# A change to a kernel

A Trainium2 kernel in raw Bass. Each change is traced through the code before it is run; then its result is given, and at the end why.

## The inputs

From the reference program:

~~~python
kernel_name = 'mk_recurrent_d1_jaxref_r8_1e2448'
~~~

The reference program's inputs, by name, type and shape:

~~~text
L0_attn_hidden_states: float32 [2, 512, 512]
L0_attn_in_proj_w: float32 [18560, 512]
L0_attn_conv_w: float32 [10240, 1, 4]
L0_attn_conv_b: float32 [10240]
L0_attn_dt_bias: float32 [128]
L0_attn_D: float32 [128]
L0_attn_norm_w: float32 [8192]
L0_attn_out_proj_w: float32 [512, 8192]
L0_ffn_w1: int32 [5504, 64]
L0_ffn_s1: float32 [11008]
L0_ffn_w2: int32 [5504, 64]
L0_ffn_s2: float32 [11008]
L0_ffn_w3: int32 [5504, 64]
L0_ffn_s3: float32 [11008]
~~~

## The kernel

This version passes the check below. Parts that the changes do not touch are left out, as marked.

~~~python
from contextlib import ExitStack
import concourse.bass as bass
from concourse import mybir
ALU = mybir.AluOpType
ACT = mybir.ActivationFunctionType
F32 = mybir.dt.float32
R32 = mybir.dt.float32r
I32 = mybir.dt.int32
P = 128
SEQS, SEQ, DIM = 2, 512, 512
KT = DIM // P
HEADS, HD = 128, 64
GROUPS, CHUNK = 8, 128
INTER = HEADS * HD
# ... lines 15 to 17 left out
NC = SEQ // CHUNK
TT = SEQS * SEQ // P
CONVS = GCH // P + 2
TILES = GCH // P
BODIES = SEQS * GROUPS
NQ = 4
Q_DT, Q_DEC, Q_CS, Q_CD = range(NQ)
# ... lines 25 to 36 left out
class Body:
    def __init__(self, n, seq, group):
        self.n, self.seq, self.group = n, seq, group
    def plus(self, d):
        m = self.seq + d
        if m == self.seq:
            return self
        return Body(self.n + d, m % SEQS, self.group + m // SEQS if m // SEQS else self.group)
    def exists(self):
        return not isinstance(self.n, int) or 0 <= self.n < BODIES
# ... lines 47 to 68 left out
def by_blocks(t):
    return paired(t) and t % 2 == 1 and t >= TILES - 1
def blocks_before(t):
    return sum(1 for u in range(t) if by_blocks(u))
def group_exists(group):
    return not isinstance(group, int) or 0 <= group < GROUPS
def gate_piece(body, k):
    if body.seq == 1 and k >= 2:
        group, pos = body.group + 1, k - 2
    elif body.seq == 0 and k < 2:
# ... lines 79 to 82 left out
def out_piece(body, k):
    return [(body.group, k)] if body.seq == 0 and body.exists() else []
def bc_piece(body, k):
    nx = body.plus(1)
    first = 3 if nx.seq else 2
# ... lines 88 to 94 left out
def by_head(ap):
    return ap.rearrange("p (c j d) -> p c j d", j=2, d=HD)
def per_token(hp, q, k, chunks):
    return (hp[:, q, k, :].rearrange("p (j c) -> p c j", j=2)[:, 0:chunks, :].unsqueeze(3)
            .broadcast_to((P, chunks, 2, HD)))
def build(nc, x, w_conv, w_gate, w_out, w_dt, conv_p, norm_p, head_p, consts, w1q, w1s, w3q, w3s,
# ... lines 101 to 108 left out
    with ExitStack() as ctx:
        def sem(name):
            return ctx.enter_context(nc.semaphore(name))
# ... lines 112 to 143 left out
        hp = [alloc(main, f"hp{h}", [NQ, TILES, 2 * NC]) for h in range(2)]
# ... lines 145 to 173 left out
        xdt = [alloc(main, "xdt0", [NC * P]), xdt1]
# ... lines 175 to 193 left out
        small_in = sem("small_in")
        wdt_in = sem("wdt_in")
        bn_done = sem("bn_done")
        lnr_done = sem("lnr_done")
        xn_done = sem("xn_done")
        xnt_done = sem("xnt_done")
        xnhi_done = sem("xnhi_done")
        xnlo_done = sem("xnlo_done")
        wdt_s = sem("wdt_s")
        wdtlo_s = sem("wdtlo_s")
        dtp_done = sem("dtp_done")
        pick_done = sem("pick_done")
        dmm_done = sem("dmm_done")
        dc_done = sem("dc_done")
        pa = sem("pa")
        pd = sem("pd")
        dt_done, wg_done = sem("dt_done"), sem("wg_done")
        qt_tr = sem("qt_tr")
        qt_ev = sem("qt_ev")
        cs_out = [sem(f"cs_out{b}") for b in range(SEQS)]
        e_out = [sem(f"e_out{b}") for b in range(SEQS)]
        hp0_ev = sem("hp0_ev")
        hp_out = sem("hp_out")
        init_p = sem("init_p")
        rawx_in = [sem(f"rawx_in{i}") for i in range(2)]
        rawb_in = sem("rawb_in")
        rawg_in = sem("rawg_in")
        gate0_in = [sem(f"gate0_in{i}") for i in range(4)]
        rawo_in = sem("rawo_in")
        hp_in = [sem(f"hp_in{i}") for i in range(2)]
        row_in = [sem(f"row_in{i}") for i in range(LM_BUFS)]
        ec_in = [sem(f"ec_in{i}") for i in range(2)]
        whi_x, whi_b, whi_g, whi_o = sem("whi_x"), sem("whi_b"), sem("whi_g"), sem("whi_o")
        ws_o = sem("ws_o")
        wlo_x, wlo_b, wlo_g, wlo_o = sem("wlo_x"), sem("wlo_b"), sem("wlo_g"), sem("wlo_o")
        xp_done, bp_done = sem("xp_done"), sem("bp_done")
        tap0_x, tap0_b = sem("tap0_x"), sem("tap0_b")
        taps_x, taps_b = sem("taps_x"), sem("taps_b")
        xs_done, bs_done = sem("xs_done"), sem("bs_done")
        gate_done = sem("gate_done")
        gev_done = sem("gev_done")
        gs_done = sem("gs_done")
        gm_mm, gm_done = sem("gm_mm"), sem("gm_done")
        bt_mm, bt_done = sem("bt_mm"), sem("bt_done")
# ... lines 238 to 243 stand in the diff
        yd_done, yo_done = sem("yd_done"), sem("yo_done")
        st_mm, st0_done, st1_done, st_done = sem("st_mm"), sem("st0_done"), sem("st1_done"), sem("st_done")
        y1_done, t0_done, add_done, yg_done = sem("y1_done"), sem("t0_done"), sem("add_done"), sem("yg_done")
        hi_done, lo_done, sq_done, sqa_done = sem("hi_done"), sem("lo_done"), sem("sq_done"), sem("sqa_done")
        o_done = sem("o_done")
        zero_done = sem("zero_done")
        acc_done = sem("acc_done")
        mamba_out = sem("mamba_out")
        q_in = [[sem(f"q_in{i}{k}") for k in range(Q_BUFS[i])] for i in range(3)]
        sh_in = sem("sh_in")
        nib_done = [sem(f"nib_done{i}") for i in range(3)]
        val_done = [sem(f"val_done{i}") for i in range(3)]
        fhi_done = [sem(f"fhi_done{i}") for i in range(3)]
        flo_done = [sem(f"flo_done{i}") for i in range(3)]
        up_done = sem("up_done")
        fs_done = sem("fs_done")
        fm_done = sem("fm_done")
        hhi_done = sem("hhi_done")
        hlo_done = sem("hlo_done")
        dn_done = sem("dn_done")
        g_done = sem("g_done")
        r1_done = sem("r1_done")
        r2_done = sem("r2_done")
        s_in = [sem(f"s_in{i}") for i in range(2)]
        o_out = [sem(f"o_out{i}") for i in range(2)]
        def sums(body):
            return ps_x if body.is_number(BODIES - 1) else ps_g
        half = [slice(NC * b, NC * (b + 1)) for b in range(SEQS)]
        def token_steps(eng, b):
            eng.wait_ge(pa, (N_SOFT + N_EXPS) * b + N_SOFT)
            eng.wait_ge(pd, N_PD * b + 1)
            eng.tensor_tensor(qt[Q_DT][:, half[b], :], qt[Q_DT][:, half[b], :], ecs[:, half[b], :],
                              ALU.add).then_inc(dt_done, 1)
            eng.wait_ge(dt_done, 3 * b + 1)
            eng.tensor_scalar(qt[Q_DT][:, half[b], :], qt[Q_DT][:, half[b], :], DT_MIN, DT_MAX, ALU.max,
                              ALU.min).then_inc(dt_done, 1)
            eng.wait_ge(dt_done, 3 * b + 2)
            eng.tensor_scalar(qt[Q_CD][:, half[b], :], qt[Q_DT][:, half[b], :], heads[:, 2:3], None,
                              ALU.mult).then_inc(dt_done, 1)
        block = ctx.enter_context(nc.Block())
        N_SOFT = 3
        N_EXPS = NC + 1
        N_PD = 1 + NC
        def gate_raw_tile(group, pos):
# ... lines 288 to 293 left out
        def bc_tile(body, i):
            return b_t[:, :] if i == 0 else c_t[:, body.seq, :]
        def bc_raw(body):
            if body.n == 0:
                return lm[3][:, 0:NC, :].rearrange("p c l -> p (c l)")
            return raw_g[:, :] if body.seq else raw_o[:, :]
# ... lines 300 to 303 left out
        def wait_hp(eng, body):
            if body.n == 0:
                eng.wait_ge(hp0_ev, NQ)
            else:
                eng.wait_ge(hp_in[body.seq], 16 * (body.group + body.seq))
# ... lines 309 to 313 left out
        def _(sp):
            for t in range(NC):
                sp.dma_start(x_in[:, t, :], x_t[t]).then_inc(x_in_s[t], 16)
            def load_hp(body):
                wait(sp, st_done, TILES * (body.n - 1))
                sp.dma_start(hp[body.seq][:, :, :, :], hp_d[body.seq, :, :, body.group]).then_inc(hp_in[body.seq], 16)
            def load_rows(body, k):
                bd, kr = at(body, k, 3)
                if bd.exists():
# ... lines 323 to 328 left out
                    sp.dma_start(lm[m % LM_BUFS][:, :, :].rearrange("p (j c) l -> p j (c l)", j=2),
                                 cs_d[bd.seq, GH * bd.group + 2 * kr:GH * bd.group + 2 * kr + 2, :]
                                 .partition_broadcast(P)).then_inc(row_in[m % LM_BUFS], 16)
            def blocks_out(t):
                if by_blocks(t):
                    sp.wait_ge(blk_done, blocks_before(t) + 1)
                    wait(sp, xtok_in, 16 * BLK * blocks_before(t))
                    sp.dma_start(xb_d.rearrange("g i c b j -> (g i) (c b j)"), z[:, 1, :]).then_inc(xb_out, 16)
            def tokens_in(t):
                if by_blocks(t):
                    sp.wait_ge(xb_out, 16 * (blocks_before(t) + 1))
                    sp.wait_ge(yd_done, t - 1)
                    for b in range(BLK):
                        sp.dma_start(xdt[1][32 * b:32 * b + 32, :].rearrange("i (c g j) -> i c g j", c=NC, g=BLK),
                                     xb_d[:, :, :, b].rearrange("g i c j -> i c g j")).then_inc(xtok_in, 16)
            def step(body, k):
# ... lines 345 to 356 left out
                if bd.exists():
# ... lines 358 to 360 left out
                    for j in range(2):
                        sp.dma_start(ec[ke % 2][HD * j:HD * j + HD, :],
                                     e_d[bd.seq, GH * bd.group + 2 * ke + j, CHUNK:SEQ].partition_broadcast(HD)
# ... lines 364 to 378 left out
                for nb, i in bc_piece(body, k + 1):
                    wait(sp, wlo_b, 2 * nb.n + i)
                    if nb.seq:
# ... lines 382 to 445 left out
                load_up(m, k, rows)
                load_down(m - 1, P)
            over_tiles(sp, load_q, 2)
            load_down(MT, MREST)
            for t in range(TT):
                if t == 0:
                    sp.wait_ge(hlo_done, 2 * (MT + 1))
                    sp.wait_ge(mamba_out, 16 * SEQS)
                wait(sp, r2_done, t - 1)
                wait(sp, o_out[t % 2], 16 * (t // 2))
                sp.dma_start(fa[:, t % 2, :], mamba_d[t]).then_inc(s_in[t % 2], 16)
                sp.dma_start(q_s[t % 2][0][:, :], x_t[t]).then_inc(s_in[t % 2], 16)
                if t:
                    store_out(sp, t - 1)
            store_out(sp, TT - 1)
            for k in range(2):
                sp.wait_ge(o_out[k], 16 * (TT // 2 + k))
        @block.tensor
        def _(pe):
            def fp32_chunks(dst, lhs, rhs, chunks):
                for c in chunks:
                    mm = pe.matmul(dst[:, c * P:(c + 1) * P], lhs(c), rhs(c), start=True, stop=True)
                return mm
            def project_bc(bd, i):
                pe.wait_ge(wlo_b, 2 * bd.n + i + 1)
                t = slice(bd.seq * SEQ, (bd.seq + 1) * SEQ)
                split_mm(pe, ps_g[:, :], [
                    (conv_hi[2][:, q, :], conv_lo[2][:, q, :], xn_hi[:, q, t], xn_lo[:, q, t])
                    for q in range(KT)]).then_inc(bp_done, 1)
            def y_off(body, k):
                n = TILES * body.n + k
                pv, kp = at(body, k, -1)
                if pv.exists():
                    pe.wait_ge(st_done, n)
                    pe.wait_ge(y1_done, n - 1 if paired(n) and k % 2 else n)
                    fp32_chunks(ps_y, lambda c: state[:, c - 1, :], lambda c: c_t[:, pv.seq, c * P:(c + 1) * P],
                                range(1, NC)).then_inc(yo_done, 1)
            def conv(body, k):
                bd, kx = at(body, k, 3)
                if bd.exists():
                    m = TILES * bd.n + kx
                    pe.wait_ge(wlo_x, m + 1)
                    wait(pe, taps_x, 3 * m)
                    t = slice(bd.seq * SEQ, (bd.seq + 1) * SEQ)
                    split_mm(pe, ps_a[:, :], [
# ... lines 491 to 497 stand in the diff
                        mm = pe.matmul(dst[HD * j:HD * j + HD, c * P:(c + 1) * P],
                                       xdt[n % 2][:, c * P + HD * j:c * P + HD * j + HD],
                                       lm[n % LM_BUFS][:, NC * j + c, :], start=True, stop=True)
                mm.then_inc(yd_done, 1)
            def two_diags(body, k):
                n = TILES * body.n + k
                pe.wait_ge(t0_done, n)
                diag(n - 1, ps_y)
                if by_blocks(n):
                    pe.wait_ge(st_done, n)
                else:
                    pe.wait_ge(xw_done, n + 1)
                diag(n, ps_x)
            def y_diag(body, k):
                n = TILES * body.n + k
                if body.exists():
                    if n == 0:
                        pe.wait_ge(pa, N_SOFT + N_EXPS + 1)
                        pe.wait_ge(pd, N_PD + 1)
                    wait(pe, t0_done, n)
                    diag(n, ps_y)
                    state_mm(body, k)
            def state_mm(body, k):
                n = TILES * body.n + k
                if body.exists():
                    pe.wait_ge(xw_done, n + 1)
                    if paired(n) and k % 2:
                        pe.wait_ge(y1_done, n + 1)
                    if k == 0:
                        pe.wait_ge(bt_done, body.n + 1)
                    fp32_chunks(ps_x, lambda c: b_tok[:, c, :], lambda c: xw[:, c * P:(c + 1) * P], range(NC - 1)
                                ).then_inc(st_mm, 1)
            def gate_mm(body, k):
                nx = body.plus(1)
                bd, kg = at(body, k, 2)
                if bd.exists():
                    m = TILES * bd.n + kg
                    pe.wait_ge(wlo_g, 8 * bd.group + 4 * (kg // 4) + 4)
                    wait(pe, gev_done, m)
                    if k == 0:
                        pe.wait_ge(bt_done, body.n + 1)
                    if k == 1 and body.exists():
                        wait(pe, rs_done, body.n)
                    if k in (4, 5) and nx.exists():
# ... lines 542 to 544 left out
                    t = slice(bd.seq * SEQ, (bd.seq + 1) * SEQ)
                    o = slice(kg % 4 * P, kg % 4 * P + P)
# ... lines 547 to 549 left out
            def out_mm(body, k):
                n = TILES * body.n + k
                po, ko = at(body, k, -2)
                if po.exists():
# ... lines 554 to 557 left out
                    for c in range(NC):
                        if ko == 0:
                            wait(pe, acc_done, NC * (po.n - 1) + c + 1)
                        o = slice(c * P, (c + 1) * P)
# ... lines 562 to 567 left out
            def extra(body, k):
# ... lines 569 to 574 left out
                if k == 6 and nx.exists():
# ... lines 576 to 578 left out
                    fp32_chunks(ps_g, lambda c: b_t[:, c * P:(c + 1) * P],
                                lambda c: c_t[:, nx.seq, c * P:(c + 1) * P], range(NC)).then_inc(gm_mm, 1)
# ... lines 581 to 586 left out
            def sum_squares(body, k):
                before = body.plus(-1)
                if k == 0 and before.exists():
# ... lines 590 to 603 left out
                    else:
                        pe.wait_ge(sqa_done, (TILES - 1) * BODIES - 1)
                        pe.wait_ge(sq_done, TILES * BODIES)
                        for c in range(NC):
                            o = slice(c * P, (c + 1) * P)
# ... lines 609 to 611 left out
            def turn_x(body, k):
                n = TILES * body.n + k
                bd, k1 = at(body, k, 1)
                if bd.exists() and not by_blocks(n + 1):
# ... lines 616 to 669 left out
            def steps_dt(b, dst):
                t = slice(b * SEQ, (b + 1) * SEQ)
# ... lines 672 to 702 left out
            for j in range(2):
                mm = pe.matmul(ps_x[:, HD * j:HD * j + HD], d_row[:, :], pick[:, j, :], start=True, stop=True)
# ... lines 705 to 724 left out
            def up(m, k, rows, b, i, last=1):
                t = slice(b * SEQ, (b + 1) * SEQ)
# ... lines 727 to 743 left out
            for t in range(TT):
# ... lines 745 to 748 left out
                for h in col_parts(t):
                    dst = bank[4 + t % 4] if h.start == 0 else bank[0]
                    for m, r in enumerate(rows):
# ... lines 752 to 754 left out
                        o = slice(t * P, (t + 1) * P)
# ... lines 756 to 760 left out
        def _(act):
            def round_x(body, k):
                bd, kx = at(body, k, 4)
                if bd.exists():
# ... lines 765 to 767 left out
                    act.activation(conv_hi[kx % 2][:, :, :], raw_x[:, kx % 2, :].rearrange("p (k j) -> p k j", k=KT),
                                   ACT.Copy).then_inc(whi_x, 1)
            def raw_bc(body, k):
                nx = body.plus(1)
                if k in (4, 5) and nx.exists():
# ... lines 773 to 778 left out
                    pos = BC_POS[i]
                    act.activation(bc_tile(nx, i), ps_g[:, :], ACT.Identity, scale=cw_all[:, nx.group, pos, 3:4],
                                   bias=cw_all[:, nx.group, pos, 4:5]).then_inc(tap0_b, 1)
            def round_bc(body, k):
                for bd, i in bc_piece(body, k):
                    act.wait_ge(rawb_in, 16 * (2 * bd.n + i + 1))
                    wait(act, bp_done, 2 * bd.n + i)
                    act.activation(conv_hi[2][:, :, :], bc_raw(bd).rearrange("p (k j) -> p k j", k=KT),
                                   ACT.Copy).then_inc(whi_b, 1)
            def round_gate(body, k):
                for group, pos in gate_piece(body, k):
                    wait_gate_piece(act, group, pos)
                    wait(act, gate_done, 2 * TILES * (group - 1) + TILES + (4 if pos < 4 else 8))
                    act.activation(gate_hi[pos // 4][:, pos % 4, :], raw_g[:, :], ACT.Copy).then_inc(whi_g, 1)
            def round_out(body, k):
                for group, pos in out_piece(body, k):
                    act.wait_ge(rawo_in, 16 * (TILES * group + pos + 1))
                    if body.is_number(0) and pos == 0:
                        act.wait_ge(xnt_done, TT)
                    if body.is_number(0) and pos == 4:
                        for b in range(SEQS):
                            act.wait_ge(cs_out[b], 16)
                            act.wait_ge(e_out[b], 16)
                        act.wait_ge(qt_tr, NQ * SEQS)
                    wait(act, o_done, 2 * TILES * (group - 1) + TILES + pos + 1)
                    if body.is_number(0) and pos == 0:
                        act.wait_ge(small_in, 16 * 4)
                    act.activation(raw_o[:, :], raw_o[:, :], ACT.Copy, scale=nw_all[:, group, pos:pos + 1]
                                   ).then_inc(ws_o, 1)
                    act.wait_ge(ws_o, TILES * group + pos + 1)
                    act.activation(wout_hi[pos // 4][:, pos % 4, :], raw_o[:, :], ACT.Copy).then_inc(whi_o, 1)
            def weights(body, k):
                round_x(body, k)
                raw_bc(body, k)
                round_bc(body, k)
                round_gate(body, k)
                round_out(body, k)
            def work_a(body, k):
                bd, k1 = at(body, k, 1)
                if bd.exists():
                    m = TILES * bd.n + k1
                    if k1 == 0:
                        wait_hp(act, bd)
                    act.wait_ge(min_done, m + 1)
                    for u in range(2 * NC):
# ... lines 824 to 829 stand in the diff
                act.activation(gate[:, kg % 4, :], gate[:, kg % 4, :], ACT.Silu).then_inc(gs_done, 1)
            def silu_x(bd, kx):
                m = TILES * bd.n + kx
                act.wait_ge(taps_x, 3 * m + 3)
                wait(act, y1_done, m - 3)
                act.activation(xt[:, kx % 4, :], z[:, kx % 2, :], ACT.Silu).then_inc(xs_done, 1)
            def gate_raw(body, k):
                bd, kg = at(body, k, 2)
                if bd.exists():
                    m = TILES * bd.n + kg
                    act.wait_ge(gate_done, m + 1)
                    wait(act, yg_done, m - 3)
                    if (m - 4) % TILES:
                        wait(act, sqa_done, (TILES - 1) * ((m - 4) // TILES) + (m - 4) % TILES)
                    act.activation(gate[:, kg % 4, :], gate_bank(body, k)[:, :], ACT.Copy).then_inc(gev_done, 1)
            def silu_bc(nx, i):
                act.wait_ge(taps_b, 3 * (2 * nx.n + i) + 3)
                act.activation(bc_tile(nx, i), bc_tile(nx, i), ACT.Silu).then_inc(bs_done, 1)
            def raw_x_conv(body, k):
                bd, kx = at(body, k, 3)
                if bd.exists():
                    m = TILES * bd.n + kx
                    pos = X_POS[kx]
                    act.wait_ge(xp_done, m + 1)
                    wait(act, xs_done, m - 1)
                    if by_blocks(m - 2):
                        act.wait_ge(xb_out, 16 * (blocks_before(m - 2) + 1))
                    act.activation(z[:, kx % 2, :], ps_a[:, :], ACT.Identity, scale=cw_all[:, bd.group, pos, 3:4],
                                   bias=cw_all[:, bd.group, pos, 4:5]).then_inc(tap0_x, 1)
            def silus(body, k):
                nx = body.plus(1)
                for d in range(2):
                    bd, kg = at(body, k, d)
                    if bd.exists():
                        silu_gate(bd, kg)
                bd, kx = at(body, k, 2)
                if bd.exists():
                    silu_x(bd, kx)
                if k in (4, 6) and nx.exists():
                    silu_bc(nx, k // 2 - 2)
            def late_silu(body, k):
                bd, kx = at(body, k, 3)
                if bd.exists():
                    silu_x(bd, kx)
            def work_b(body, k):
                raw_x_conv(body, k)
                rest(body, k)
            def rest(body, k):
                n = TILES * body.n + k
                if k % 2 == 0:
                    silus(body, k)
                pv, kp = at(body, k, -1)
                gate_first = paired(n) and k % 2
                if gate_first:
                    gate_raw(body, k)
                if pv.exists():
                    act.wait_ge(yg_done, n)
                    wait(act, o_done, n - 2)
                    act.activation(y_hi[:, kp % 2, :], yt[:, kp % 2, :], ACT.Copy).then_inc(hi_done, 1)
                    if kp == 0:
                        wait(act, ss_mm, pv.n)
                        wait(act, sqa_done, (TILES - 1) * pv.n)
                    if pv.is_number(0) and kp == 0:
                        act.wait_ge(pa, 2 * N_SOFT + N_EXPS)
                    act.activation(sq_tile(kp), yt[:, kp % 2, :], ACT.Square, scale=GCH ** -0.5).then_inc(sq_done, 1)
                if not gate_first:
                    gate_raw(body, k)
                if k % 2 == 0:
# ... lines 898 to 903 stand in the diff
                for t in range(NC * b, NC * b + NC):
                    act.wait_ge(xnt_done, t + 1)
                    act.activation(xn_hi[:, :, t * P:(t + 1) * P],
                                   bank[4 + t % 4][:, :].rearrange("p (k j) -> p k j", k=KT), ACT.Copy
                                   ).then_inc(xnhi_done, 1)
            def softplus(b, src):
                soft_exp(b, src)
                soft_ln(b)
            def soft_exp(b, src):
                n_pa = (N_SOFT + N_EXPS) * b
                if b == 0:
                    act.wait_ge(small_in, 16 * 4)
                act.wait_ge(dtp_done, b + 1)
                act.activation(qt[Q_DEC][:, half[b], :].rearrange("p c l -> p (c l)"), src[:, :],
                               ACT.Abs, bias=heads[:, 0:1]).then_inc(pa, 1)
                act.wait_ge(pa, n_pa + 1)
                act.activation(soft[:, half[b], :], qt[Q_DEC][:, half[b], :], ACT.Exp, scale=-1.0).then_inc(pa, 1)
            def soft_ln(b):
                act.wait_ge(pa, (N_SOFT + N_EXPS) * b + 2)
                act.activation(ecs[:, half[b], :], soft[:, half[b], :], ACT.Ln, bias=1.0).then_inc(pa, 1)
            def send_sums(b):
                act.wait_ge(pd, N_PD * (b + 1))
                act.dma_start(cs_d[b].rearrange("h (c l) -> h c l", c=NC), qt[Q_CS][:, half[b], :]).then_inc(cs_out[b], 16)
            def decays(b):
                act.activation(ecs[:, half[b], :], qt[Q_CS][:, half[b], :], ACT.Exp).then_inc(pa, 1)
                for c in range(NC * b, NC * b + NC):
                    act.activation(qt[Q_DEC][:, c, :], qt[Q_CS][:, c, :], ACT.Exp, bias=qt[Q_CS][:, c, CHUNK - 1:CHUNK],
                                   scale=-1.0).then_inc(pa, 1)
                act.wait_ge(pa, (N_SOFT + N_EXPS) * b + N_SOFT + 1)
                act.dma_start(e_d[b].rearrange("h (c l) -> h c l", c=NC), ecs[:, half[b], :]).then_inc(e_out[b], 16)
            def stage_hp(b):
                if b:
                    act.wait_ge(hp_out, 16 * b)
                for q in (Q_CS, Q_CD):
                    act.wait_ge(qt_tr, NQ * b + q + 1)
                    act.activation(stage[:, q, :, :, :].rearrange("p g k (j c) -> p c (g k) j", c=NC),
                                   qt_bank[q][:, :].rearrange("p (c u j) -> p c u j", c=NC, j=2),
                                   ACT.Copy, scale=-1.0 if q == Q_CS else 1.0).then_inc(qt_ev, 1)
            def first_hp():
                for q in range(NQ):
                    act.wait_ge(qt_tr, q + 1)
                    act.activation(hp[0][:, q, :, :].rearrange("p k (j c) -> p c k j", c=NC),
                                   qt_bank[q][:, :].rearrange("p (c g k j) -> p g c k j", c=NC, g=GROUPS, j=2)[:, 0],
                                   ACT.Copy, scale=-1.0 if q == Q_CS else 1.0).then_inc(hp0_ev, 1)
            act.dma_start(ident[:, :], consts[0]).then_inc(ident_in, 16)
# ... lines 949 to 954 left out
            act.activation(wdt_hi[:, :, :], wdt_raw[:, :, :], ACT.Copy).then_inc(wdt_s, 1)
# ... lines 956 to 968 left out
            for j in range(2):
                o = slice(HD * j, HD * j + HD)
                act.activation(dc_all[o, :, :], ps_x[o, o].rearrange("p (g k) -> p g k", g=GROUPS), ACT.Copy
                               ).then_inc(dc_done, 1)
            raw_bc(FILL, 5)
            silu_bc(Body(0, 0, 0), 0)
            raw_x_conv(FILL, 6)
            first_hp()
            silu_bc(Body(0, 0, 0), 1)
            silu_x(Body(0, 0, 0), 0)
            silu_x(Body(0, 0, 0), 1)
            gate_raw(FILL, 6)
            round_x(FILL, 7)
            work_a(FILL, 7)
            raw_x_conv(FILL, 7)
            gate_raw(FILL, 7)
            stage_hp(0)
            soft_exp(1, ps_y)
            def send_hp(k):
                for b in range(SEQS):
                    if k == 2 * b + 1:
                        act.wait_ge(qt_ev, NQ * (b + 1))
                        act.dma_start(hp_d[b], stage[:, :, :, :, :]).then_inc(hp_out, 16)
            def first_steps(body, k):
                if k in (1, 2):
                    raw_x_conv(body, k)
                    round_x(body, k)
                if k == 2:
                    send_sums(1)
                    decays(1)
                if k == 3:
                    stage_hp(1)
                else:
                    work_a(body, k)
                if k in (0, 3):
                    raw_x_conv(body, k)
                    round_x(body, k)
                if k == 0:
                    soft_ln(1)
                if k == 3:
                    work_a(body, k)
                round_bc(body, k)
                round_gate(body, k)
                round_out(body, k)
                rest(body, k)
                send_hp(k)
            def step(body, k):
                if body.n == 0 and k < 4:
                    first_steps(body, k)
                else:
                    work_a(body, k)
                    weights(body, k)
                    work_b(body, k)
            def unpack(m, k, h, rows, parts):
                for i in parts:
                    act.wait_ge(val_done[i], m + 1)
                    if i < 2:
                        wait(act, up_done, 2 * m - 2)
                        act.activation(up_hi[i][k][:, :, 0:rows],
                                       up_cols(q_s[i][k % Q_BUFS[i]], rows),
                                       ACT.Copy).then_inc(fhi_done[i], 1)
                    else:
                        act.activation(w2_hi[0:rows, m, :], q_s[i][0][0:rows, :], ACT.Copy).then_inc(fhi_done[i], 1)
            def ahead(s):
                if s == 5:
                    act.wait_ge(bs_done, 2 * BODIES)
                    act.wait_ge(wlo_g, 8 * GROUPS)
                    act.wait_ge(wlo_o, TILES * GROUPS)
                if s in (5, 6):
                    unpack(0, 0, 0, P, UP[s - 5:s - 4])
            def drain(k):
                if k == 1:
                    unpack(1, 1, 0, P, UP)
            over_bodies(act, step, ahead, drain=drain)
            act.wait_ge(acc_done, NC * BODIES)
            unpack(0, 0, 0, P, DOWN)
            def silus_up(m, k, rows):
                for b in range(SEQS):
                    act.wait_ge(up_done, 2 * m + b + 1)
                    wait(act, fm_done, 2 * m + b - 1)
                    act.activation(fa[0:rows, b, :], bank[4 * k + 2 * b][0:rows, :], ACT.Silu).then_inc(fs_done, 1)
            def hidden(m, k, rows):
                for b in range(SEQS):
                    act.wait_ge(fm_done, 2 * m + b + 1)
                    act.activation(h_hi[0:rows, m, b * SEQ:(b + 1) * SEQ], fh[0:rows, b, :],
                                   ACT.Copy).then_inc(hhi_done, 1)
            staggered(act, unpack, hidden, silus_up)
            for t in range(TT):
                for i, h in enumerate(col_parts(t)):
                    act.wait_ge(dn_done, t + i + 1)
                    if t == 0:
                        act.wait_ge(hlo_done, 2 * (MT + 1))
                    wait(act, o_out[t % 2], 16 * (t // 2))
                    src = bank[4 + t % 4] if i == 0 else bank[0]
                    act.activation(fh[:, t % 2, h], src[:, h], ACT.Silu).then_inc(g_done, 1)
            act.wait_ge(r2_done, TT + 1)
            act.dma_start(out_t[TT - 1][:, DIM // 2:DIM], fh[:, (TT - 1) % 2, DIM // 2:DIM]).then_inc(o_out[(TT - 1) % 2], 16)
        @block.vector
        def _(dve):
            def taps(bd, pos, dst, src, ready, done, i):
                dve.wait_ge(ready, i + 1)
                for d in range(1, 4):
                    if d > 1:
                        dve.wait_ge(done, 3 * i + d - 1)
                    dve.scalar_tensor_tensor(dst[:, d:SEQ], src[:, 0:SEQ - d], cw_all[:, bd.group, pos, 3 - d:4 - d],
                                             dst[:, d:SEQ], ALU.mult, ALU.add).then_inc(done, 1)
            def mask_gm(body, k):
                n = TILES * body.n + k
                nx = body.plus(1)
                if k == 7 and nx.exists():
                    dve.wait_ge(gm_mm, nx.n + 1)
                    wait(dve, sc_done, n + 1)
                    dve.tensor_tensor(gm[:, :, :], ps_g[:, :].rearrange("p (c l) -> p c l", c=NC),
                                      mask[:, :].unsqueeze(1).broadcast_to((P, NC, CHUNK)), ALU.mult
                                      ).then_inc(gm_done, 1)
            def smallest(body, k):
                bd, kr = at(body, k, 2)
                if bd.exists():
                    m = TILES * bd.n + kr
                    if kr == 0:
                        wait_hp(dve, bd)
                    dve.wait_ge(row_in[m % LM_BUFS], 16 * (m // LM_BUFS + 1))
                    dve.scalar_tensor_tensor(lm[m % LM_BUFS][:, :, :],
                                             hp[bd.seq][:, Q_CS, kr, :].unsqueeze(2).broadcast_to((P, 2 * NC, CHUNK)),
                                             -1.0, lm[m % LM_BUFS][:, :, :], ALU.mult, ALU.min).then_inc(min_done, 1)
            def scores(body, k):
                bd, k1 = at(body, k, 1)
                if bd.exists():
                    m = TILES * bd.n + k1
                    dve.wait_ge(exp_done, m + 1)
                    if k1 == 0:
                        dve.wait_ge(gm_done, bd.n + 1)
                    lm_c = lm[m % LM_BUFS][:, :, :].rearrange("p (j c) l -> p j (c l)", j=2)
                    dve.scalar_tensor_tensor(lm_c, lm_c, 1.0, gm[:, :, :].rearrange("p c l -> p (c l)").unsqueeze(1)
                                             .broadcast_to((P, 2, SEQ)), ALU.mult, ALU.mult).then_inc(sc_done, 1)
            def step(body, k):
                n = TILES * body.n + k
                nx = body.plus(1)
                pv, kp = at(body, k, -1)
                before = body.plus(-1)
                def sums_by_token():
                    dve.wait_ge(ss_mm, before.n + 1)
                    wait(dve, rv_done, before.n)
                    if body.exists():
                        dve.tensor_reduce(tok_sum[:, :], sums(before)[:, :].rearrange("p (c j) -> p c j", c=NC),
                                          mybir.AxisListType.X, ALU.add).then_inc(red_done, 1)
                        dve.wait_ge(red_done, before.n + 1)
                    dve.tensor_scalar(rstd_sum[:, :], tok_sum[:, :] if body.exists() else sums(before)[:, 0:NC], EPS,
                                      None, ALU.add).then_inc(rs_done, 1)
                def decayed():
                    dve.wait_ge(yo_done, n)
                    dve.wait_ge(ec_in[kp % 2], 32 * (TILES // 2 * pv.n + kp // 2 + 1))
                    dve.tensor_tensor(ec[kp % 2][:, :], ps_y[:, P:NC * P], ec[kp % 2][:, :], ALU.mult
# ... lines 1122 to 1138 stand in the diff
                            wait_hp(dve, body)
                        wait(dve, yd_done, n - 1)
                        dve.tensor_tensor(by_head(xdt[n % 2][:, :]), by_head(ps_x[:, :]),
                                          per_token(hp[body.seq], Q_DT, k, NC), ALU.mult).then_inc(xdt_done, 1)
# ... lines 1143 to 1149 stand in the diff
                    dve.transpose(z[:, 1, :], xt[:, (k + 2) % 4, :]).then_inc(blk_done, 1)
                if k == 1 and before.exists() and body.exists():
                    sums_by_token()
                if k == 0 and body.exists():
                    dve.wait_ge(bt_mm, body.n + 1)
                    wait(dve, st_mm, n)
                    dve.tensor_copy(b_tok[:, :, :], ps_g[:, :].rearrange("p (c n) -> p c n", c=NC)
                                    ).then_inc(bt_done, 1)
                mask_gm(body, k)
                if k in (4, 5) and nx.exists():
                    taps(nx, BC_POS[k - 4], bc_tile(nx, k - 4), ps_g, tap0_b, taps_b, 2 * nx.n + k - 4)
                if k == 2 and before.exists():
                    dve.wait_ge(rv_done, before.n + 1)
                    dve.wait_ge(o_done, TILES * (before.n + 1))
                    dve.wait_ge(zero_done, 1)
                    wait(dve, acc_done, NC * before.n)
                    for c in range(NC):
                        t = NC * before.seq + c
                        dve.scalar_tensor_tensor(acc[:, t, :], ps_o[c][:, :], rstd[:, c:c + 1], acc[:, t, :],
                                                 ALU.mult, ALU.add).then_inc(acc_done, 1)
                if n == 1:
                    token_steps(dve, 1)
                elif n == 2:
                    smallest(body, 1)
                elif n == 3:
                    stage_hp(1)
                    smallest(body, 2)
                    smallest(body, 3)
                else:
                    smallest(body, k)
                crowded = (k == 2 and before.exists()) or (k in (4, 5) and nx.exists()) or n in (1, 2, 3)
                crowded = crowded or by_blocks(n)
                if not crowded:
                    scores(body, k)
                def inner(ky, src):
                    m = TILES * body.n + ky
                    dve.wait_ge(yd_done, m + 1)
                    wait(dve, lo_done, m - 1)
                    wait(dve, sq_done, m - 1)
                    dve.scalar_tensor_tensor(yt[:, ky % 2, :], xt[:, ky % 4, :], dc_all[:, body.group, ky:ky + 1],
                                             src[:, :], ALU.mult, ALU.add).then_inc(y1_done, 1)
                def taps_x_conv():
                    bd, kx = at(body, k, 3)
                    if bd.exists():
                        taps(bd, X_POS[kx], z[:, kx % 2, :], ps_a, tap0_x, taps_x, TILES * bd.n + kx)
# ... lines 1195 to 1200 left out
                if body.exists():
# ... lines 1202 to 1204 left out
                    for c in range(1, NC - 1):
                        dve.wait_ge((st0_done, st1_done)[c - 1], n + 1 if c == 1 else 2 * n + 2)
                        for j in range(2):
                            o = slice(HD * j, HD * j + HD)
                            ins = dve.scalar_tensor_tensor(
                                state[:, c, o], state[:, c - 1, o], hp[body.seq][:, Q_CD, k, NC * j + c:NC * j + c + 1],
                                ps_x[:, c * P + HD * j:c * P + HD * j + HD], ALU.mult, ALU.add)
# ... lines 1212 to 1229 left out
            def norm(g):
                dve.wait_ge(lnr_done, 2 * g + 2)
                for t in range(*LN_TILES[g]):
                    dve.tensor_scalar(x_in[:, t, :], x_in[:, t, :], mv[:, t, 0:1], ln_r[:, t:t + 1], ALU.subtract,
                                      ALU.mult).then_inc(xn_done, 1)
            def low_xn(b):
                for t in range(NC * b, NC * b + NC):
                    dve.wait_ge(xnhi_done, t + 1)
                    o = slice(t * P, (t + 1) * P)
                    dve.tensor_tensor(xn_lo[:, :, o], bank[4 + t % 4][:, :].rearrange("p (k j) -> p k j", k=KT),
                                      xn_hi[:, :, o].bitcast(F32), ALU.subtract).then_inc(xnlo_done, 1)
            def relu_dt(b, src):
                dve.wait_ge(pa, (N_SOFT + N_EXPS) * b + 1)
                dve.tensor_scalar(qt[Q_DT][:, half[b], :].rearrange("p c l -> p (c l)"), src[:, :],
                                  heads[:, 0:1], 0.0, ALU.add, ALU.max).then_inc(pd, 1)
            def cumulate(b):
                dve.wait_ge(dt_done, 3 * (b + 1))
                for c in range(NC * b, NC * b + NC):
                    dve.tensor_tensor_scan(qt[Q_CS][:, c, :], ones[:, :], qt[Q_CD][:, c, :], 0.0, ALU.mult,
                                           ALU.add).then_inc(pd, 1)
            def stage_hp(b):
                if b:
                    dve.wait_ge(hp_out, 16 * b)
                for q in (Q_DT, Q_DEC):
# ... lines 1254 to 1295 left out
            def unpack(m, k, h, rows, parts):
                for i in parts:
                    if isinstance(m, int) and m == 0:
                        dve.wait_ge(sh_in, 16)
                    if i < 2:
# ... lines 1301 to 1306 left out
                        dve.scalar_tensor_tensor(sc, q, 1.0, sc, ALU.mult, ALU.mult).then_inc(val_done[i], 1)
                    else:
# ... lines 1309 to 1314 left out
                        dve.scalar_tensor_tensor(q_s[i][0][0:rows, :], q_raw[i][0][0:rows, :], 1.0,
                                                 q_s[i][0][0:rows, :], ALU.mult, ALU.mult).then_inc(val_done[i], 1)
# ... lines 1317 to 1324 left out
            def hidden(m, k, rows):
                for b in range(SEQS):
                    dve.wait_ge(fs_done, 2 * m + b + 1)
                    wait(dve, hlo_done, 2 * m + b - 1)
                    dve.tensor_tensor(fh[0:rows, b, :], bank[4 * k + 2 * b + 1][0:rows, :], fa[0:rows, b, :],
                                      ALU.mult).then_inc(fm_done, 1)
            staggered(dve, unpack, hidden)
            for t in range(TT):
                for i, h in enumerate(col_parts(t)):
                    dve.wait_ge(g_done, t + i + 1)
                    dve.wait_ge(s_in[t % 2], 32 * (t // 2 + 1))
                    dve.tensor_tensor(fh[:, t % 2, h], fh[:, t % 2, h], fa[:, t % 2, h], ALU.mult).then_inc(r1_done, 1)
                    dve.wait_ge(r1_done, t + i + 1)
                    dve.scalar_tensor_tensor(fh[:, t % 2, h], fh[:, t % 2, h], 1.0, q_s[t % 2][0][:, h], ALU.mult,
                                             ALU.add).then_inc(r2_done, 1)
        @block.gpsimd
        def _(pool):
            pool.memset(neg_half[:, :], -0.5).then_inc(init_p, 1)
            pool.memset(one[:, :], 1.0).then_inc(init_p, 1)
            def deviation(g):
                t = slice(*LN_TILES[g])
# ... lines 1346 to 1351 left out
            def weigh(b):
                pool.wait_ge(pa, (N_SOFT + N_EXPS) * (b + 1))
                pool.wait_ge(pd, N_PD * (b + 1))
                pool.tensor_tensor(qt[Q_DEC][:, half[b], :], qt[Q_DEC][:, half[b], :], qt[Q_DT][:, half[b], :],
                                   ALU.mult).then_inc(wg_done, 1)
# ... lines 1357 to 1379 left out
            def step(body, k):
                n = TILES * body.n + k
                pv, kp = at(body, k, -1)
# ... lines 1383 to 1388 left out
                def gated():
# ... lines 1390 to 1395 left out
                    pool.tensor_tensor(yt[:, kp % 2, :], yt[:, kp % 2, :], gate[:, kp % 4, :], ALU.mult
                                       ).then_inc(yg_done, 1)
                def sum_sq():
                    pool.wait_ge(sq_done, n)
                    wait(pool, sqa_done, (TILES - 1) * pv.n + kp - 1)
                    pool.tensor_tensor(sq_sum[:, :], sq_sum[:, :], sq_tile(kp), ALU.add).then_inc(sqa_done, 1)
                if pv.exists() and not chain_late:
# ... lines 1403 to 1430 left out
                if low_first and pv.exists():
                    low_y(body, k)
                if pv.exists() and kp > 0 and body.exists() and not (paired(n) and k == 0):
                    sum_sq()
                if pv.exists() and not low_first:
# ... lines 1436 to 1475 left out
            def hidden(m, k, rows):
                for b in range(SEQS):
                    t = slice(b * SEQ, (b + 1) * SEQ)
# ... lines 1479 to 1491 left out
def col_parts(t):
    return [slice(0, DIM // 2), slice(DIM // 2, DIM)] if t == TT - 1 else [slice(0, DIM)]
# ... lines 1494 to 1564 left out
~~~

## The check

Each version is built for the chip and then run in the instruction-level simulator with its race detector on. The run must end, and the outputs must be finite and agree with the reference within bounds. A version can fail by a data race, a semaphore race, a deadlock, NaN or inf, wrong values, a read of memory that it has not written, or a refusal by the build. The simulator fills memory that was never written with NaN and refuses most reads of bytes that still belong to an earlier tile.

## Change 1, to the kernel above

~~~diff
--- before.py
+++ after.py
@@ -238,6 +238,7 @@
         ss_mm, rs_done, rv_done = sem("ss_mm"), sem("rs_done"), sem("rv_done")
         red_done = sem("red_done")
         tx_done = sem("tx_done")
+        xdt_act = sem("xdt_act")
         blk_done, xb_out, xtok_in = sem("blk_done"), sem("xb_out"), sem("xtok_in")
         xdt_done, xw_done = sem("xdt_done"), sem("xw_done")
         min_done, exp_done, sc_done = sem("min_done"), sem("exp_done"), sem("sc_done")
@@ -491,7 +492,10 @@
                         (conv_hi[kx % 2][:, q, :], conv_lo[kx % 2][:, q, :], xn_hi[:, q, t], xn_lo[:, q, t])
                         for q in range(KT)]).then_inc(xp_done, 1)
             def diag(n, dst):
-                pe.wait_ge(xdt_done, n + 1)
+                if by_blocks(n):
+                    pe.wait_ge(xdt_act, blocks_before(n) + 1)
+                else:
+                    pe.wait_ge(xdt_done, n + 1 - blocks_before(n))
                 pe.wait_ge(sc_done, n + 1)
                 for c in range(NC):
                     for j in range(2):
@@ -824,6 +828,16 @@
                         e = act.activation(lm[m % LM_BUFS][:, u, :], lm[m % LM_BUFS][:, u, :], ACT.Exp,
                                            bias=hp[bd.seq][:, Q_CS, k1, u:u + 1])
                     e.then_inc(exp_done, 1)
+            def weigh_x(body, k):
+                n = TILES * body.n + k
+                if by_blocks(n):
+                    act.wait_ge(xw_done, n + 1)
+                    for c in range(NC):
+                        for j in range(2):
+                            o = slice(c * P + HD * j, c * P + HD * j + HD)
+                            e = act.activation(xdt[1][:, o], xdt[1][:, o], ACT.Copy,
+                                               scale=hp[body.seq][:, Q_DT, k, NC * j + c:NC * j + c + 1])
+                    e.then_inc(xdt_act, 1)
             def silu_gate(bd, kg):
                 m = TILES * bd.n + kg
                 act.wait_ge(gev_done, m + 1)
@@ -898,6 +912,7 @@
                     late_silu(body, k)
             def step(body, k):
                 work_a(body, k)
+                weigh_x(body, k)
                 weights(body, k)
                 work_b(body, k)
             def round_xn(b):
@@ -1122,17 +1137,12 @@
                                       ).then_inc(t0_done, 1)
                 if k == 1 and before.exists() and not body.exists():
                     sums_by_token()
-                if by_blocks(n):
-                    decayed()
                 if body.exists():
                     if by_blocks(n):
                         dve.wait_ge(xtok_in, 16 * BLK * (blocks_before(n) + 1))
                         dve.wait_ge(st_mm, n)
                         dve.tensor_tensor(by_head(xw[:, :]), by_head(xdt[1][:, 0:(NC - 1) * P]),
                                           per_token(hp[body.seq], Q_DEC, k, NC - 1), ALU.mult).then_inc(xw_done, 1)
-                        dve.wait_ge(xw_done, n + 1)
-                        dve.tensor_tensor(by_head(xdt[1][:, :]), by_head(xdt[1][:, :]),
-                                          per_token(hp[body.seq], Q_DT, k, NC), ALU.mult).then_inc(xdt_done, 1)
                     else:
                         dve.wait_ge(tx_done, n + 1 - blocks_before(n))
                         if k == 0:
@@ -1143,7 +1153,7 @@
                         wait(dve, st_mm, n)
                         dve.tensor_tensor(by_head(xw[:, :]), by_head(ps_x[:, 0:(NC - 1) * P]),
                                           per_token(hp[body.seq], Q_DEC, k, NC - 1), ALU.mult).then_inc(xw_done, 1)
-                if pv.exists() and not by_blocks(n):
+                if pv.exists():
                     decayed()
                 if by_blocks(n + 2):
                     dve.wait_ge(xs_done, n + 3)
~~~

### Trace

1. The hunks, in order.
 - Semaphores: `xdt_act` is added.
 - PE `diag`: for `by_blocks(n)` it waits `xdt_act >= blocks_before(n) + 1`; otherwise it waits `xdt_done >= n + 1 - blocks_before(n)`.
 - ACT: a new function `weigh_x` waits `xw_done`, scales `xdt[1]` in place in 8 activations by `hp[..., Q_DT, k, NC*j+c]`, and increments `xdt_act`.
 - ACT: a call `weigh_x(body, k)` goes into the `def step` that stands directly before `def round_xn(b)`.
 - DVE: the early `decayed()` for block tiles is removed, and so are the in-place `xdt[1]` multiply, its `xw_done` self-wait and its `xdt_done` increment.
 - DVE: `decayed()` now runs after the `xw` work for every tile whose `pv.exists()`.

2. Tile numbers. `TILES = GCH // P`. The value of GCH is left out, but HEADS*HD = 8192 over GROUPS = 8 suggests 1024, so TILES = 8. This agrees with `k == 7` as the last k in `mask_gm`. `by_blocks(t)` needs `paired(t)`, odd t and t >= 7. The body of `paired` is left out. Block tiles are therefore odd and never among n = 0..3, so the `first_steps` branch has none.

3. Do the `xdt_done` counts agree? DVE now increments `xdt_done` only in the `else` branch, once per non-block tile. Before tile n there are n - blocks_before(n) such tiles, so its own increment makes n + 1 - blocks_before(n). For n = 0 that is 1. If 7 is the first block tile, n = 8 gives 8 + 1 - 1 = 8, and tiles 0..6 and 8 are eight increments. The new wait is exact for printed users. Whether a left-out line also waits on `xdt_done` cannot be read.

4. Is `weigh_x` itself legal and correct in layout? `by_head` splits columns as (c j d), so the slice `c * P + HD * j` of width HD is head j of chunk c. `per_token` reads q with (j c), which is index NC*j + c, as the new scale does. A `[P, 1]` scale on an ACT Copy is the per-partition pointer operand that the Trainium skill allows for ACTIVATE. The output is SBUF. For the first four values of (c, j), columns 0..63, 64..127, 128..191 and 192..255 are covered; for c = 3, j = 1, columns 448..511. The whole 512 is covered once.

5. Would the in-place write race? DVE reads `xdt[1]` for `xw`, and ACT waits `xw_done >= n + 1` before overwriting. DVE itself waited `xtok_in` for the DMA, so the landing is ordered transitively. The next load, `tokens_in(t)`, waits `yd_done >= t - 1`, which follows the matmuls of tile t-2. As written, the function's body is ordered on both sides.

6. Could `hp` be reloaded under the new read? `load_hp` waits `st_done >= TILES * (body.n - 1)`. `state_mm` for an odd paired tile waits `y1_done >= n + 1`. `inner` produces that after `yd_done >= n + 1`, so after `diag(n)`, so after `xdt_act`. The reload would come behind the ACT read.

7. Is `decayed()` safe at its later place? It waits `yo_done >= n`, and the `xw` work ahead of it waits `xtok_in` and `st_mm >= n`. The printed producers of `st_mm` n are `state_mm` of tile n-1, which is even and so has no `y1_done` wait. `two_diags` waits `t0_done >= n` explicitly, so the removal drops no ordering for `ps_y`. The SP lines around `tokens_in` calls are left out; nothing printed makes them wait on the moved increment.

8. The removed DVE self-wait on `xw_done` guarded only the removed overwrite of `xdt[1]`. PE's own reader, `state_mm`, still has `pe.wait_ge(xw_done, n + 1)`. No other printed access relied on it.

9. Who calls `weigh_x`? The call was added to the `step` made of `work_a`, `weigh_x`, `weights`, `work_b`, just before `def round_xn(b)`. Further down the same ACT function stands a second `def step(body, k)`:
 `if body.n == 0 and k < 4: first_steps(body, k)` / `else: work_a(body, k)` / `weights(body, k)` / `work_b(body, k)`.
 This rebinds the local name `step`. Only after it comes `over_bodies(act, step, ahead, drain=drain)`. Python evaluates the argument at that call, so the second definition is passed, and it has no `weigh_x`. The diff does not touch it.

10. Could another path reach `weigh_x`? The printed calls between the two definitions are `raw_bc(FILL, 5)`, `round_x(FILL, 7)`, `work_a(FILL, 7)` and similar helpers, none of them `step` or `weigh_x`. `work_a`, `weights`, `work_b`, `rest` and `first_steps` are printed, and none calls it. The left-out lines of the ACT block after the first `step` are setup around `ident` and `wdt_hi`; even a call of the first `step` there could not serve tiles through body 15. The diff adds one call only, so no unchanged line can call a name that did not exist. Thus no ACT instruction increments `xdt_act`.

11. Follow the consequence on PE. At the first block tile, say n = 7 with blocks_before(7) = 0, `two_diags` calls `diag(7, ps_x)`, which emits `pe.wait_ge(xdt_act, 1)`. The semaphore stays at 0. PE stops there, `yd_done` does not reach 8, `inner` on DVE waits on it, and `st_mm` for tile 7 never comes. DVE no longer performs the multiply, so nothing substitutes. Wrong values would need `diag` to pass, and it does not.

12. Does a block tile exist at all? The passing code has a whole DMA path (`xb_d`, `xtok_in`, `blk_done`) and a DVE branch for it, and the change is written for it. `paired` is unseen, but a predicate that is false everywhere would make that path dead. The new semaphore is one more beside the printed list, among the 256 on the core, of which some are reserved, so an earlier stop by the build is not likely.

13. Weighing: the layout, counts and reuse orders hold. The certain fault is the edit to a shadowed `step`, leaving a wait on a semaphore with no producer. It is met at the first block tile on every schedule. The forecast is a hang.

Verdict before the run: it deadlocks (chance of passing: 4 in 100).

### Result

The version deadlocked.

~~~text
DeadlockException: Deadlock detected!
simulate(): machine quiescent with 5 timeline(s) still parked — deadlock:
  The program has branches, so an instruction said to be still to come may never run.
  Core 0: PE is stuck at I-2739 (EventSemaphore, just before kernel.py:502): xdt_act (Sem182) is 0 and must be >= 1. Nothing found on this core adds to it.
  Core 0: PL is stuck at I-21679 (EventSemaphore, just before kernel.py:1388): hi_done (Sem201) is 6 and must be >= 7. ACT I-12423 (Activation, kernel.py:902) would add 1, but comes 3 instructions after I-12419, where ACT is stuck; 121 more instructions would add to it.
  Core 0: ACT is stuck at I-12419 (EventSemaphore, just before kernel.py:858): gate_done (Sem170) is 9 and must be >= 10. PE I-2762 (Matmult, kernel.py:93) would add 1, but comes 21 instructions after I-2739, where PE is stuck; 118 more instructions would add to it.
  Core 0: SP is stuck at I-186 (DMACopy, kernel.py:330): yd_done (Sem191) is 7 and must be >= 8. PE I-2747 (Matmult, kernel.py:502) would add 1, but comes 8 instructions after I-2739, where PE is stuck; 120 more instructions would add to it.
  Core 0: DVE is stuck at I-17081 (EventSemaphore, just before kernel.py:1199): yd_done (Sem191) is 7 and must be >= 8. PE I-2747 (Matmult, kernel.py:502) would add 1, but comes 8 instructions after I-2739, where PE is stuck; 120 more instructions would add to it.
~~~

## Trying a fix

Steps 9 to 11 found this. PE waits at line 502 for `xdt_act` >= 1, and nothing on the core adds to it. The call of `weigh_x` must stand in the ACT `step` that `over_bodies` receives, ahead of the `gate_done` >= 10 wait where ACT stops.

~~~diff
--- before.py
+++ after.py
@@ -1033,4 +1033,5 @@
                 else:
                     work_a(body, k)
+                    weigh_x(body, k)
                     weights(body, k)
                     work_b(body, k)
~~~

ACT now scales `xdt[1]` and raises `xdt_act` before its `gate_done` wait. DVE had already passed the `xw` work and stood at `yd_done` >= 8, so `xw_done` >= 8 does not wait in a circle there. The next `xw_done` increment follows the state matmuls. Left-out step orders in later bodies, and a block tile whose DVE work needs later ACT work, remain the risk. A pass is likely. Chance of passing: 85 in 100.

The patched version passed the check.

The pass confirms that `xdt_act` now has a producer and that its place ahead of the `gate_done` wait closes no circle in later bodies either, a risk that the forecast tied to left-out step orders. The patch cures the fault, adds no order beyond what the change intended and gives up no part of it. The call in the first, shadowed `step` is dead and could be removed. The patched version was not run on a chip.

## Why change 1 failed

The deciding rule is Python name binding, read from the code: a second `def` of one name in one scope replaces the first, and a call takes the value bound when it runs. Before the change DVE did this multiply in its own `step` and incremented `xdt_done`, so the shadowed ACT definition did no harm. A chip would hang as well: the Trainium skill's page on debugging hangs names an unsatisfiable semaphore wait as a cause (not run).

The trace in hindsight. The verdict before the run was right, and for the true cause. Step 9 decided it, with step 10 excluding other callers and step 11 following PE; all three hold.

Steps 2, 3, 7, 10 and 12 rested partly on left-out lines: GCH, the body of `paired`, possible further waits on `xdt_done`, the SP calls and the ACT setup. The failing run settles that a block tile exists and that nothing increments `xdt_act`. The patched version leaves the layout, the counts and the moved `decayed()` of steps 3 to 7 as the change wrote them, and it passes in the simulator.

To carry over. When work moves to another engine through a new helper and semaphore, check that the call sits in the definition actually passed to the driver, since a later `def` of the same name in the same scope replaces the earlier one and leaves the wait without a producer.
